# Two fused layers with per-sequence adapters and top-2 routed low-rank experts

A Trainium2 kernel in raw Bass, and a series of changes to it. Each change is traced through the code, then its result is given.

For each of two layers the tensor engine multiplies tiles of `w0` with `ext` to form the folded weights `p_hl`, then four chunks of 512 token columns pass through those weights, the per-sequence adapters and the gated experts. Most operands are split into a high half by a scalar copy and a low half by a vector subtract, and a product is made of three matmuls. The sync engine issues the DMAs, GpSimd rebuilds the residual in `out_st`, and the vector engine computes the gates and adds each output tile in `finish`. Several SBUF buffers share bytes, and `ps` is used by bank: 0 to 5 for products, `S_BANK` 6 and `H_BANK` 7. Hand-placed semaphores with running counts order all of it, across chunks and across layers.

## The inputs

The reference program's inputs, by name, type and shape:

~~~text
x: float32 [8, 256, 1024]
itok_B_1_7: int32 [8]
itok_B_6_15: int32 [8]
L0_cond_weight: float32 [1024, 1024]
L0_cond_bias: float32 [1024]
L0_cond_lora_a_weights: float32 [8, 16, 1024]
L0_cond_lora_b_weights: float32 [8, 1024, 16]
L0_cond_scaling_factors: float32 [8]
L0_ffn_W_base: float32 [1024, 1024]
L0_ffn_b_base: float32 [1024]
L0_ffn_W_router: float32 [8, 1024]
L0_ffn_lora_A: float32 [8, 16, 1024]
L0_ffn_lora_B: float32 [8, 1024, 16]
L1_cond_base_weight: float32 [1024, 1024]
L1_cond_base_bias: float32 [1024]
L1_cond_lora_A_w: float32 [32, 16, 1024]
L1_cond_lora_B_w: float32 [32, 1024, 16]
L1_ffn_base_W: float32 [1024, 1024]
L1_ffn_router_W: float32 [8, 1024]
L1_ffn_lora_A: float32 [8, 1024, 16]
L1_ffn_lora_B: float32 [8, 16, 1024]
~~~

## The kernel

This version passes the check below.

~~~python
from contextlib import ExitStack
import concourse.bass as bass
from concourse import mybir
LAYERS = 2
D = 1024
P = 128
KT = D // P
BATCH, SEQ = 8, 256
T = BATCH * SEQ
CH = 512
NCH = T // CH
BPC = CH // SEQ
TT = CH // P
R = 16
NE = 8
ER = NE * R
EXT = D + ER + NE
OB = ((0, 388), (388, 388), (776, 384))
NOB = len(OB)
RT = KT + 1
UNITS = RT * NOB
K_ORDER = (5, 6, 7, 4, 0, 1, 2, 3)
LOW = BPC * R
ONES_ROW = 3 * LOW
STACK = ONES_ROW + 2
SROWS = STACK + NE
SLOTS = 4
GROUPS = ((0, 1, 2), (3, 4, 5), (6, 7))
CHAIN = 12
def fused_layers(nc, xT, w0, ext, lb, a_tab, b_tab, scale_tab, ids, b0, b1, ident, smask, iota, rtail, out):
    f32, f32r = mybir.dt.float32, mybir.dt.float32r
    ALU = mybir.AluOpType
    ACT = mybir.ActivationFunctionType
    ds = bass.ds
    ctx = ExitStack()
    with ctx:
        sem_names = (
            "d_ids d_const d_w0a d_w0b d_lb d_adapt_a d_b d_scale d_b0 d_b1 d_bw d_stack d_bias_rows "
            "w0_hi w0_lo e_hi e_lo lb_hi lb_lo p_hi p_lo acc_zero acc_half acc_done bias_r_done bias_hi bias_lo bwr_done router_cols "
            "scale_one mul_done zero_cols "
            "pe_unit pe_brow pe_bias pe_s pe_h pe_logit pe_gate pe_out pe_xfree "
            "sx_done low_hi low_lo h_done shi_done slo_done gap_done exp_done gate_done hg_done hg_hi hg_lo "
            "x_hi x_lo resid_done out_done dve_step"
        ).split()
        S = {n: ctx.enter_context(nc.semaphore(n)) for n in sem_names}
        d_w0 = [S["d_w0a"], S["d_w0b"]]
        d_e = [ctx.enter_context(nc.semaphore(f"d_e{k}")) for k in range(KT)]
        d_x = [ctx.enter_context(nc.semaphore(f"d_x{i}")) for i in range(SLOTS)]
        d_out = [ctx.enter_context(nc.semaphore(f"d_out{i}")) for i in range(SLOTS)]
        base = -(-nc.sbuf_base // 64) * 64
        at = [base]
        def place(name, shape, dt, offset=None):
            size = 4
            for n in shape[1:]:
                size *= n
            if offset is None:
                offset = at[0]
                at[0] += -(-size // 32) * 32
            return nc.alloc_sbuf_tensor_at(name, shape, dt, offset=offset)
        E_TILE = 2 * EXT * 4
        e_at = at[0]
        e_hl = place("e_hl", [P, KT, 2, EXT], f32r)
        e_raw = place("e_raw", [P, KT, 2, EXT], f32, e_at)
        x_hl = place("x_hl", [P, KT, 2, CH], f32r, e_at)
        lb_hl = place("lb_hl", [P, 2, D], f32r, e_at + 4 * E_TILE)
        lb_raw = place("lb_raw", [P, 2, D], f32, e_at + 4 * E_TILE)
        w0_at = at[0]
        w0_hl = place("w0_hl", [P, 2, 2, D], f32r)
        w0_raw = place("w0_raw", [P, 2, 2, D], f32, w0_at)
        bias_hl = place("bias_hl", [1, 2, EXT], f32r, w0_at)
        p_hl = place("p_hl", [P, KT, 2, EXT], f32r)
        s_hl = place("s_hl", [P, KT, 2, SROWS], f32r)
        a_raw = place("a_raw", [P, BATCH, KT, R], f32)
        stack = place("stack", [STACK, D + ER], f32r)
        out_at = at[0]
        out_st = place("out_st", [P, SLOTS, CH], f32)
        acc = place("acc", [P, EXT], f32, out_at)
        x_at = at[0]
        x_st = place("x_st", [P, SLOTS, CH], f32)
        b_raw = place("b_raw", [P, BATCH, KT, R], f32, x_at)
        misc_at = at[0]
        h_sb = place("h_sb", [P, CH], f32)
        hg_at = at[0]
        hg = place("hg", [P, CH], f32)
        gates = place("gates", [P, TT, ER], f32, hg_at)
        hg_hl = place("hg_hl", [P, 2, CH], f32r)
        sx = place("sx", [SROWS, CH], f32)
        low_mv = place("low_mv", [STACK, CH], f32r)
        bw_st = place("bw_st", [P, NOB, 2, OB[0][1]], f32r, misc_at)
        ident_sb = place("ident_sb", [P, P], f32)
        iota_sb = place("iota_sb", [P, TT, NE], f32)
        smask_sb = place("smask_sb", [SROWS, BPC + 1], f32)
        ones_sb = place("ones_sb", [P, 1], f32)
        scale_sb = place("scale_sb", [SROWS, BATCH], f32)
        mul_sb = place("mul_sb", [SROWS, BATCH], f32)
        rlog = place("rlog", [SROWS, NE], f32)
        bwr = place("bwr", [P, NE], f32)
        bias_r = place("bias_r", [1, NE], f32)
        b0_sb = place("b0_sb", [P, KT], f32)
        ids_sb = place("ids_sb", [1, LAYERS * BATCH], mybir.dt.int32)
        lg = place("lg", [P, TT, NE], f32)
        top = place("top", [P, TT, 8], f32)
        top_i = place("top_i", [P, TT, 8], mybir.dt.uint32)
        top_f = place("top_f", [P, TT, 8], f32)
        gap = place("gap", [P, TT, 1], f32)
        ex = place("ex", [P, TT, 1], f32)
        den = place("den", [P, TT, 1], f32)
        wa = place("wa", [P, TT, 1], f32)
        wb = place("wb", [P, TT, 1], f32)
        ma = place("ma", [P, TT, NE], f32)
        mb = place("mb", [P, TT, NE], f32)
        assert at[0] <= nc.sbuf_usable_end, at[0] - nc.sbuf_usable_end
        ps = ctx.enter_context(nc.psum_tensor("ps", [P, 8, 512], f32))
        S_BANK, H_BANK = 6, 7
        x1 = nc.dram_tensor("x1_scratch", (D, T), f32, kind="Internal").ap()
        bw_dram = nc.dram_tensor("bw_scratch", (LAYERS, P, 2, EXT), f32, kind="Internal").ap()
        bwr_dram = nc.dram_tensor("bwr_scratch", (LAYERS, P, NE), f32, kind="Internal").ap()
        src_of, dst_of = (xT, x1), (x1, out)
        def x_after(k):
            return ((k + 1) * 2 * CH * 4 - 1) // E_TILE + 1
        def by_tile(v):
            return v.rearrange("p (k b r) -> p k b r", k=KT, b=BATCH)
        block = ctx.enter_context(nc.Block())
        @block.sync
        def _(sp):
            def load_first(l):
                if l:
                    sp.wait_ge(S["pe_unit"], UNITS * l)
                    sp.wait_ge(S["d_bias_rows"], 48 * l)
                sp.dma_start(w0_raw[:, 0, 1, :], w0[l, 0]).then_inc(d_w0[0], 16)
                for k in K_ORDER[:3]:
                    sp.dma_start(e_raw[:, k, 1, :], ext[l, k * P:(k + 1) * P, :]).then_inc(d_e[k], 16)
            def load_fold(l):
                for k in K_ORDER[3:]:
                    if l and k == 4:
                        sp.wait_ge(S["pe_out"], KT * NCH * l)
                    if l and k == K_ORDER[4]:
                        sp.wait_ge(S["pe_xfree"], KT * NCH * l)
                        sp.wait_ge(S["resid_done"], KT * NCH * l)
                    sp.dma_start(e_raw[:, k, 1, :], ext[l, k * P:(k + 1) * P, :]).then_inc(d_e[k], 16)
                sp.dma_start(w0_raw[:, 1, 1, :], w0[l, 1]).then_inc(d_w0[1], 16)
                if l == 0:
                    for dst, src in ((ident_sb, ident), (iota_sb, iota), (smask_sb, smask), (rlog, rtail)):
                        sp.dma_start(dst[:], src).then_inc(S["d_const"], 16)
                sp.dma_start(b0_sb[:], b0[l]).then_inc(S["d_b0"], 16)
                sp.wait_ge(S["acc_zero"], l + 1)
                sp.dma_start(acc[0:1, :], b1[l]).then_inc(S["d_b1"], 16)
                if l == 0:
                    sp.wait_ge(S["d_ids"], 16)
                first, count = ((0, 8), (8, 32))[l]
                who = [sp.value_load(ids_sb[0:1, BATCH * l + b:BATCH * l + b + 1], min_val=0, max_val=count - 1)
                       for b in range(BATCH)]
                a_l, b_l, s_l = (tab[first:first + count] for tab in (a_tab, b_tab, scale_tab))
                sp.wait_ge(S["scale_one"], l + 1)
                if l:
                    sp.wait_ge(S["slo_done"], NCH * l)
                    sp.wait_ge(S["x_lo"], KT * NCH * l)
                for b in range(BATCH):
                    sp.dma_start(a_raw[:, b:b + 1, :, :].rearrange("p o k r -> p (o k r)"),
                                 a_l[ds(who[b], 1)].rearrange("o p n -> (o p) n")).then_inc(S["d_adapt_a"], 16)
                    sp.dma_start(scale_sb[0:ONES_ROW, b:b + 1],
                                 s_l[ds(who[b], 1)].broadcast_to([ONES_ROW, 1])).then_inc(S["d_scale"], 16)
                for b in range(BATCH):
                    sp.dma_start(b_raw[:, b:b + 1, :, :].rearrange("p o k r -> p (o k r)"),
                                 b_l[ds(who[b], 1)].rearrange("o p n -> (o p) n")).then_inc(S["d_b"], 16)
            def load_rows(l):
                with sp.Fori(0, (KT - 2) // 2) as pair:
                    for odd in range(2):
                        sp.wait_ge(S["pe_unit"], pair * (2 * NOB) + (UNITS * l + (1 + odd) * NOB))
                        sp.dma_start(w0_raw[:, odd, 1, :],
                                     w0[l, ds(pair * 2 + (2 + odd), 1)].rearrange("o p n -> (o p) n")
                                     ).then_inc(d_w0[odd], 16)
            def load_x(l, g, c, ks):
                for k in ks:
                    if not (isinstance(g, int) and g * KT + k < SLOTS):
                        sp.wait_ge(S["x_lo"], g * KT + (k - SLOTS + 1))
                    sp.dma_start(x_st[:, k % SLOTS, :],
                                 src_of[l][k * P:(k + 1) * P, ds(c * CH, CH)]).then_inc(d_x[k % SLOTS], 16)
            def store(l, g, c, ms):
                for m in ms:
                    sp.wait_ge(S["out_done"], g * KT + (m + 1))
                    sp.dma_start(dst_of[l][m * P:(m + 1) * P, ds(c * CH, CH)],
                                 out_st[:, m % SLOTS, :]).then_inc(d_out[m % SLOTS], 16)
            def load_stack(l, c):
                for i, hl in enumerate((0, 1, 0)):
                    sp.dma_start(stack[i * LOW:(i + 1) * LOW, :].bitcast(f32),
                                 bw_dram[l, ds(c * LOW, LOW), hl, 0:D + ER]).then_inc(S["d_stack"], 16)
                sp.dma_start(rlog[0:LOW, :], bwr_dram[l, ds(c * LOW, LOW), :]).then_inc(S["d_stack"], 16)
            sp.dma_start(ids_sb[:], ids).then_inc(S["d_ids"], 16)
            load_first(0)
            for l in range(LAYERS):
                g0 = NCH * l
                load_fold(l)
                load_rows(l)
                sp.wait_ge(S["w0_lo"], RT * (l + 1))
                if l:
                    for s in range(SLOTS):
                        sp.wait_ge(d_out[s], 16 * (KT // SLOTS) * NCH * l)
                load_x(l, g0, 0, range(SLOTS))
                load_x(l, g0, 0, range(SLOTS, KT))
                sp.wait_ge(S["pe_brow"], (KT - 1) * l + 5)
                sp.wait_ge(S["acc_done"], KT * l + 5)
                sp.dma_start(lb_raw[:, 1, :], lb[l]).then_inc(S["d_lb"], 16)
                for ob, (o, n) in enumerate(OB):
                    sp.wait_ge(S["p_lo"], UNITS * l + KT * NOB + ob + 1)
                    sp.dma_start(bw_dram[l, :, :, o:o + n], bw_st[:, ob, :, 0:n].bitcast(f32)).then_inc(S["d_bw"], 16)
                sp.wait_ge(S["bwr_done"], l + 1)
                sp.dma_start(bwr_dram[l], bwr[:]).then_inc(S["d_bw"], 16)
                sp.wait_ge(S["bias_r_done"], l + 1)
                sp.wait_ge(S["bias_lo"], NOB * (l + 1))
                for hl in range(2):
                    sp.dma_start(stack[ONES_ROW + hl:ONES_ROW + hl + 1, :].bitcast(f32),
                                 bias_hl[:, hl, 0:D + ER].bitcast(f32)).then_inc(S["d_bias_rows"], 16)
                sp.dma_start(rlog[ONES_ROW:ONES_ROW + 1, :], bias_r[:]).then_inc(S["d_bias_rows"], 16)
                sp.wait_ge(S["d_bw"], 64 * (l + 1))
                load_stack(l, 0)
                def chunk(c, last):
                    g = c + g0
                    if last and l + 1 < LAYERS:
                        load_first(l + 1)
                    if not last:
                        load_x(l, g + 1, c + 1, range(SLOTS))
                    store(l, g, c, range(6))
                    if not last:
                        load_x(l, g + 1, c + 1, range(SLOTS, KT))
                        sp.wait_ge(S["pe_out"], g * KT + KT)
                        load_stack(l, c + 1)
                    store(l, g, c, range(6, KT))
                with sp.Fori(0, NCH - 1) as c:
                    chunk(c, False)
                chunk(NCH - 1, True)
            for s in range(SLOTS):
                sp.wait_ge(d_out[s], 16 * (KT // SLOTS) * NCH * LAYERS)
        @block.tensor
        def _(pe):
            def split_product(dst, w_hi, w_lo, m_hi, m_lo, start, stop):
                nc.tensor.matmul(dst, w_hi, m_hi, start=start, stop=False)
                nc.tensor.matmul(dst, w_hi, m_lo, start=False, stop=False)
                return nc.tensor.matmul(dst, w_lo, m_hi, start=False, stop=stop)
            def fold_unit(buf, bank, k, ob, start, stop):
                o, n = OB[ob]
                w = [w0_hl[:, buf, hl, k * P:(k + 1) * P] for hl in range(2)]
                return split_product(ps[:, bank, 0:n], w[0], w[1], e_hl[:, k, 0, o:o + n], e_hl[:, k, 1, o:o + n],
                                     start, stop)
            def row_tile(l, rt, odd, reused):
                pe.wait_ge(S["w0_lo"], rt + (RT * l + 1))
                for ob in range(NOB):
                    if reused:
                        pe.wait_ge(S["p_lo"], rt * NOB + (UNITS * l + ob - 2 * NOB + 1))
                    for i, k in enumerate(K_ORDER):
                        last = fold_unit(odd, odd * NOB + ob, k, ob, i == 0, i == KT - 1)
                    last.then_inc(S["pe_unit"], 1)
            for l in range(LAYERS):
                pe.wait_ge(S["w0_lo"], RT * l + 1)
                if l:
                    pe.wait_ge(S["out_done"], KT * NCH * l)
                for i, k in enumerate(K_ORDER):
                    pe.wait_ge(S["e_lo"], KT * l + i + 1)
                    for ob in range(NOB):
                        last = fold_unit(0, ob, k, ob, i == 0, i == KT - 1)
                        if i == KT - 1:
                            last.then_inc(S["pe_unit"], 1)
                row_tile(l, 1, 1, False)
                with pe.Fori(0, (KT - 2) // 2) as pair:
                    row_tile(l, pair * 2 + 2, 0, True)
                    row_tile(l, pair * 2 + 3, 1, True)
                pe.wait_ge(S["w0_lo"], RT * (l + 1))
                pe.wait_ge(S["p_lo"], UNITS * l + 7 * NOB)
                for k in range(KT):
                    for ob in range(NOB):
                        last = fold_unit(0, ob, k, ob, k == 0, k == KT - 1)
                        if k == KT - 1:
                            last.then_inc(S["pe_unit"], 1)
                    if k < KT - 1:
                        last.then_inc(S["pe_brow"], 1)
                pe.wait_ge(S["acc_done"], KT * (l + 1))
                pe.wait_ge(S["p_lo"], UNITS * l + KT * NOB)
                for ob, (o, n) in enumerate(OB):
                    nc.tensor.matmul(ps[0:1, NOB + ob, 0:n], ones_sb[:], acc[:, o:o + n],
                                     start=True, stop=True).then_inc(S["pe_bias"], 1)
                pe.wait_ge(S["router_cols"], l + 1)
                with pe.Fori(0, NCH) as c:
                    g = c + NCH * l
                    pe.wait_ge(S["slo_done"], g + 1)
                    pe.wait_ge(S["hg_done"], g)
                    for k in range(KT):
                        pe.wait_ge(S["x_lo"], g * KT + (k + 1))
                        last = split_product(ps[0:SROWS, S_BANK, :], s_hl[:, k, 0, :], s_hl[:, k, 1, :],
                                             x_hl[:, k, 0, :], x_hl[:, k, 1, :], k == 0, k == KT - 1)
                    last.then_inc(S["pe_s"], 1)
                    pe.wait_ge(S["h_done"], g)
                    for k in range(KT):
                        split_product(ps[:, H_BANK, :], p_hl[:, k, 0, D:D + ER], p_hl[:, k, 1, D:D + ER],
                                      x_hl[:, k, 0, :], x_hl[:, k, 1, :], k == 0, False)
                    pe.wait_ge(S["low_lo"], g + 1)
                    pe.wait_ge(S["d_stack"], g * 64 + 64)
                    pe.wait_ge(S["d_bias_rows"], 48 * (l + 1))
                    nc.tensor.matmul(ps[:, H_BANK, :], stack[:, D:D + ER], low_mv[:], start=False,
                                     stop=True).then_inc(S["pe_h"], 1)
                    for t in range(TT):
                        last = nc.tensor.matmul(ps[:, S_BANK, t * NE:(t + 1) * NE], sx[:, t * P:(t + 1) * P],
                                                rlog[:], start=True, stop=True)
                    last.then_inc(S["pe_logit"], 1)
                    def main(group, freeing):
                        for k in range(KT):
                            for m in group:
                                last = split_product(ps[:, m % 6, :], p_hl[:, k, 0, m * P:(m + 1) * P],
                                                     p_hl[:, k, 1, m * P:(m + 1) * P],
                                                     x_hl[:, k, 0, :], x_hl[:, k, 1, :], k == 0, False)
                            if freeing:
                                last.then_inc(S["pe_xfree"], 1)
                    def low_and_experts(group):
                        for m in group:
                            cols = slice(m * P, (m + 1) * P)
                            nc.tensor.matmul(ps[:, m % 6, :], stack[:, cols], low_mv[:], start=False, stop=False)
                            split_product(ps[:, m % 6, :], lb_hl[:, 0, cols], lb_hl[:, 1, cols],
                                          hg_hl[:, 0, :], hg_hl[:, 1, :], False, True).then_inc(S["pe_out"], 1)
                    pe.wait_ge(S["out_done"], g * KT)
                    pe.wait_ge(S["p_lo"], UNITS * (l + 1))
                    main(GROUPS[0], False)
                    pe.wait_ge(S["gate_done"], g + 1)
                    for t in range(TT):
                        last = nc.tensor.matmul(ps[:, S_BANK, t * P:(t + 1) * P],
                                                gates[:, t, :],
                                                ident_sb[:], start=True, stop=True)
                    last.then_inc(S["pe_gate"], 1)
                    pe.wait_ge(S["bias_lo"], NOB * (l + 1))
                    main(GROUPS[1], False)
                    pe.wait_ge(S["hg_lo"], g + 1)
                    pe.wait_ge(S["lb_lo"], l + 1)
                    low_and_experts(GROUPS[0])
                    low_and_experts(GROUPS[1])
                    pe.wait_ge(S["out_done"], g * KT + 2)
                    main(GROUPS[2], True)
                    low_and_experts(GROUPS[2])
        @block.scalar
        def _(act):
            def w0_split(l, buf, loads):
                act.wait_ge(d_w0[buf], loads)
                nc.scalar.copy(w0_hl[:, buf, 0, :], w0_raw[:, buf, 1, :]).then_inc(S["w0_hi"], 1)
            def e_split(l, i):
                k = K_ORDER[i]
                act.wait_ge(d_e[k], 16 * (l + 1))
                nc.scalar.copy(e_hl[:, k, 0, :], e_raw[:, k, 1, :]).then_inc(S["e_hi"], 1)
            def first(l):
                w0_split(l, 0, 16 * (KT // 2) * l + 16)
                for i in range(3):
                    e_split(l, i)
            def p_evac(l, rt, odd):
                for ob, (o, n) in enumerate(OB):
                    act.wait_ge(S["pe_unit"], rt * NOB + (UNITS * l + ob + 1))
                    act.reg_add(act_idle, act_idle, 1)
                    nc.scalar.copy(p_hl[:, ds(rt, 1), 0, o:o + n],
                                   ps[:, odd * NOB + ob, 0:n].unsqueeze(1)).then_inc(S["p_hi"], 1)
            def step(l, rt, odd):
                p_evac(l, rt, odd)
                w0_split(l, odd, rt * 8 + (16 * (KT // 2) * l + (24 if odd else 32)))
            act_idle = act.alloc_register("act_idle")
            act.reg_mov(act_idle, 0)
            first(0)
            for l in range(LAYERS):
                for i in range(3, KT):
                    e_split(l, i)
                w0_split(l, 1, 16 * (KT // 2) * l + 16)
                act.wait_ge(S["d_const"], 64)
                act.wait_ge(S["d_adapt_a"], 16 * BATCH * (l + 1))
                if l:
                    act.wait_ge(S["pe_s"], NCH * l)
                else:
                    act.wait_ge(S["zero_cols"], 1)
                def s_split(b):
                    for i in range(3):
                        last = nc.scalar.copy(
                            s_hl[:, :, 0, i * LOW:(i + 1) * LOW].rearrange("p k (j r) -> p k j r", j=BPC),
                            a_raw[:, ds(b, BPC), :, :].rearrange("p j k r -> p k j r"))
                    last.then_inc(S["shi_done"], 1)
                s_split(0)
                step(l, 0, 0)
                step(l, 1, 1)
                with act.Fori(0, 2) as pair:
                    step(l, pair * 2 + 2, 0)
                    step(l, pair * 2 + 3, 1)
                p_evac(l, KT - 2, 0)
                act.wait_ge(S["d_b"], 16 * BATCH * (l + 1))
                nc.scalar.copy(by_tile(w0_hl[:, 0, 0, :]),
                               b_raw[:].rearrange("p b k r -> p k b r")).then_inc(S["w0_hi"], 1)
                p_evac(l, KT - 1, 1)
                def x_split(g, k, fresh):
                    act.wait_ge(d_x[k % SLOTS], g * (16 * KT // SLOTS) + 16 * (k // SLOTS + 1))
                    if fresh:
                        act.wait_ge(S["pe_brow"], (KT - 1) * l + x_after(k))
                        act.wait_ge(S["acc_done"], KT * l + x_after(k))
                    else:
                        act.wait_ge(S["pe_xfree"], (g - 1) * KT + (k + 1))
                        act.wait_ge(S["resid_done"], (g - 1) * KT + (k + 1))
                    nc.scalar.copy(x_hl[:, k, 0, :], x_st[:, k % SLOTS, :]).then_inc(S["x_hi"], 1)
                for k in range(KT):
                    x_split(NCH * l, k, True)
                for ob, (o, n) in enumerate(OB):
                    act.wait_ge(S["pe_unit"], UNITS * l + KT * NOB + ob + 1)
                    nc.scalar.copy(bw_st[:, ob, 0, 0:n], ps[:, ob, 0:n]).then_inc(S["p_hi"], 1)
                act.wait_ge(S["pe_unit"], UNITS * (l + 1))
                for ob, (o, n) in enumerate(OB):
                    act.wait_ge(S["pe_bias"], NOB * l + ob + 1)
                    nc.scalar.copy(bias_hl[:, 0, o:o + n], ps[0:1, NOB + ob, 0:n]).then_inc(S["bias_hi"], 1)
                act.wait_ge(S["d_lb"], 16 * (l + 1))
                nc.scalar.copy(lb_hl[:, 0, :], lb_raw[:, 1, :]).then_inc(S["lb_hi"], 1)
                def chunk(c, last):
                    g = c + NCH * l
                    act.wait_ge(S["sx_done"], g + 1)
                    nc.scalar.copy(low_mv[:], sx[0:STACK, :]).then_inc(S["low_hi"], 1)
                    if not last:
                        s_split(c * BPC + BPC)
                    act.wait_ge(S["pe_h"], g + 1)
                    nc.scalar.copy(h_sb[:], ps[:, H_BANK, :]).then_inc(S["h_done"], 1)
                    act.wait_ge(S["gap_done"], g + 1)
                    nc.scalar.activation(ex[:], gap[:], ACT.Exp).then_inc(S["exp_done"], 1)
                    act.wait_ge(S["hg_done"], g + 1)
                    nc.scalar.copy(hg_hl[:, 0, :], hg[:]).then_inc(S["hg_hi"], 1)
                    if not last:
                        for k in range(KT):
                            x_split(g + 1, k, False)
                with act.Fori(0, NCH - 1) as c:
                    chunk(c, False)
                chunk(NCH - 1, True)
                if l + 1 < LAYERS:
                    first(l + 1)
        @block.vector
        def _(dve):
            def sub(dst, a, b):
                return nc.vector.tensor_tensor(dst, a, b, ALU.subtract)
            def w0_split(l, rt, buf):
                dve.wait_ge(S["w0_hi"], rt + (RT * l + 1))
                sub(w0_hl[:, buf, 1, :], w0_raw[:, buf, 1, :],
                    w0_hl[:, buf, 0, :].bitcast(f32)).then_inc(S["w0_lo"], 1)
            def e_split(l, i):
                k = K_ORDER[i]
                dve.wait_ge(S["e_hi"], KT * l + i + 1)
                sub(e_hl[:, k, 1, :], e_raw[:, k, 1, :], e_hl[:, k, 0, :].bitcast(f32)).then_inc(S["e_lo"], 1)
            def first(l):
                w0_split(l, 0, 0)
                for i in range(3):
                    e_split(l, i)
            def acc_row(l, k):
                for hl in range(2):
                    if hl:
                        dve.wait_ge(S["acc_half"], k + (KT * l + 1))
                    else:
                        dve.wait_ge(S["acc_done"], k + KT * l)
                    ins = nc.vector.scalar_tensor_tensor(
                        acc[:].unsqueeze(1), e_hl[:, ds(k, 1), hl, :].bitcast(f32), b0_sb[:, ds(k, 1)],
                        acc[:].unsqueeze(1), op0=ALU.mult, op1=ALU.add)
                    ins.then_inc(S["acc_done" if hl else "acc_half"], 1)
            def p_evac(l, rt, odd):
                for ob, (o, n) in enumerate(OB):
                    dve.wait_ge(S["p_hi"], rt * NOB + (UNITS * l + ob + 1))
                    sub(p_hl[:, ds(rt, 1), 1, o:o + n], ps[:, odd * NOB + ob, 0:n].unsqueeze(1),
                        p_hl[:, ds(rt, 1), 0, o:o + n].bitcast(f32)).then_inc(S["p_lo"], 1)
            def step(l, rt, odd):
                acc_row(l, rt - 1)
                p_evac(l, rt, odd)
                w0_split(l, rt + 2, odd)
            nc.vector.memset(ones_sb[:], 1.0)
            nc.vector.memset(s_hl[:].bitcast(f32), 0.0).then_inc(S["zero_cols"], 1)
            nc.vector.memset(scale_sb[:], 1.0).then_inc(S["scale_one"], 1)
            first(0)
            for l in range(LAYERS):
                for i in range(3, KT):
                    e_split(l, i)
                w0_split(l, 1, 1)
                def s_split(g, b):
                    dve.wait_ge(S["shi_done"], g + 1)
                    for i in range(3):
                        v = [s_hl[:, :, hl, i * LOW:(i + 1) * LOW].rearrange("p k (j r) -> p k j r", j=BPC)
                             for hl in range(2)]
                        last = sub(v[1], a_raw[:, ds(b, BPC), :, :].rearrange("p j k r -> p k j r"),
                                   v[0].bitcast(f32))
                    last.then_inc(S["slo_done"], 1)
                s_split(NCH * l, 0)
                dve.wait_ge(S["d_const"], 64)
                dve.wait_ge(S["d_scale"], 16 * BATCH * (l + 1))
                for j in range(BPC):
                    last = nc.vector.tensor_scalar(
                        mul_sb[:].rearrange("p (c j) -> p c j", j=BPC)[:, :, j],
                        scale_sb[:].rearrange("p (c j) -> p c j", j=BPC)[:, :, j],
                        smask_sb[:, j:j + 1], None, ALU.mult)
                last.then_inc(S["mul_done"], 1)
                if l == 0:
                    dve.wait_ge(S["mul_done"], 1)
                    nc.vector.memset(scale_sb[:], 1.0).then_inc(S["scale_one"], 1)
                dve.wait_ge(S["d_b0"], 16 * (l + 1))
                dve.wait_ge(S["d_b1"], 16 * (l + 1))
                dve.wait_ge(S["e_lo"], KT * (l + 1))
                p_evac(l, 0, 0)
                w0_split(l, 2, 0)
                step(l, 1, 1)
                with dve.Fori(0, 2) as pair:
                    step(l, pair * 2 + 2, 0)
                    step(l, pair * 2 + 3, 1)
                acc_row(l, KT - 3)
                p_evac(l, KT - 2, 0)
                dve.wait_ge(S["w0_hi"], RT * (l + 1))
                sub(by_tile(w0_hl[:, 0, 1, :]), b_raw[:].rearrange("p b k r -> p k b r"),
                    by_tile(w0_hl[:, 0, 0, :]).bitcast(f32)).then_inc(S["w0_lo"], 1)
                acc_row(l, KT - 2)
                p_evac(l, KT - 1, 1)
                dve.wait_ge(S["p_lo"], UNITS * l + KT * NOB)
                nc.vector.tensor_copy(s_hl[:, :, :, STACK:SROWS],
                                      p_hl[:, :, :, D + ER:EXT]).then_inc(S["router_cols"], 1)
                acc_row(l, KT - 1)
                def x_split(g, k):
                    dve.wait_ge(S["x_hi"], g * KT + (k + 1))
                    sub(x_hl[:, k, 1, :], x_st[:, k % SLOTS, :],
                        x_hl[:, k, 0, :].bitcast(f32)).then_inc(S["x_lo"], 1)
                for k in range(KT):
                    x_split(NCH * l, k)
                for ob, (o, n) in enumerate(OB):
                    dve.wait_ge(S["p_hi"], UNITS * l + KT * NOB + ob + 1)
                    sub(bw_st[:, ob, 1, 0:n], ps[:, ob, 0:n],
                        bw_st[:, ob, 0, 0:n].bitcast(f32)).then_inc(S["p_lo"], 1)
                n = OB[-1][1]
                nc.vector.tensor_copy(bwr[:], ps[:, NOB - 1, n - NE:n]).then_inc(S["bwr_done"], 1)
                for ob, (o, n) in enumerate(OB):
                    dve.wait_ge(S["bias_hi"], NOB * l + ob + 1)
                    sub(bias_hl[:, 1, o:o + n], ps[0:1, NOB + ob, 0:n],
                        bias_hl[:, 0, o:o + n].bitcast(f32)).then_inc(S["bias_lo"], 1)
                nc.vector.tensor_copy(bias_r[:], ps[0:1, 2 * NOB - 1, n - NE:n]).then_inc(S["bias_r_done"], 1)
                dve.wait_ge(S["lb_hi"], l + 1)
                sub(lb_hl[:, 1, :], lb_raw[:, 1, :], lb_hl[:, 0, :].bitcast(f32)).then_inc(S["lb_lo"], 1)
                dve.wait_ge(S["d_bw"], 64 * (l + 1))
                dve.wait_ge(S["mul_done"], l + 1)
                def chunk(c, last):
                    g = c + NCH * l
                    count = [0]
                    def chain(ins, wait=True):
                        ins.then_inc(S["dve_step"], 1)
                        count[0] += 1
                        if wait:
                            dve.wait_ge(S["dve_step"], g * CHAIN + count[0])
                    dve.wait_ge(S["pe_s"], g + 1)
                    for j in range(BPC):
                        ins = nc.vector.tensor_scalar(
                            sx[:, j * SEQ:(j + 1) * SEQ], ps[0:SROWS, S_BANK, j * SEQ:(j + 1) * SEQ],
                            mul_sb[:, ds(c * BPC + j, 1)], smask_sb[:, BPC:BPC + 1], ALU.mult, ALU.add)
                    ins.then_inc(S["sx_done"], 1)
                    dve.wait_ge(S["low_hi"], g + 1)
                    third = slice(2 * LOW, 3 * LOW)
                    sub(low_mv[third, :], sx[third, :], low_mv[third, :].bitcast(f32)).then_inc(S["low_lo"], 1)
                    if not last:
                        s_split(g + 1, c * BPC + BPC)
                    dve.wait_ge(S["pe_logit"], g + 1)
                    chain(nc.vector.tensor_copy(lg[:].rearrange("p t e -> p (t e)"), ps[:, S_BANK, 0:TT * NE]))
                    nc.vector.memset(gap[:], 0.0)
                    for t in range(TT):
                        ins = nc.vector.max(top[:, t, :], lg[:, t, :])
                    chain(ins)
                    sub(gap[:], top[:, :, 1:2], top[:, :, 0:1]).then_inc(S["gap_done"], 1)
                    for t in range(TT):
                        ins = nc.vector.max_index(top_i[:, t, :], top[:, t, :], lg[:, t, :])
                    chain(ins)
                    chain(nc.vector.tensor_copy(top_f[:], top_i[:]))
                    chain(nc.vector.tensor_tensor(ma[:], iota_sb[:], top_f[:, :, 0:1].broadcast_to([P, TT, NE]),
                                                  ALU.is_equal), False)
                    chain(nc.vector.tensor_tensor(mb[:], iota_sb[:], top_f[:, :, 1:2].broadcast_to([P, TT, NE]),
                                                  ALU.is_equal), False)
                    dve.wait_ge(S["exp_done"], g + 1)
                    chain(nc.vector.tensor_scalar(den[:], ex[:], 1.0, None, ALU.add))
                    chain(nc.vector.reciprocal(wb[:], den[:]))
                    chain(nc.vector.tensor_scalar(wa[:], wb[:], 2.0, None, ALU.mult))
                    chain(nc.vector.tensor_tensor(den[:], ex[:], wa[:], ALU.mult))
                    chain(nc.vector.tensor_tensor(ma[:], ma[:], wa[:].broadcast_to([P, TT, NE]), ALU.mult), False)
                    chain(nc.vector.tensor_tensor(mb[:], mb[:], den[:].broadcast_to([P, TT, NE]), ALU.mult))
                    nc.vector.tensor_tensor(gates[:].rearrange("p t (e r) -> p (t e) r", r=R),
                                            *(m[:].rearrange("p t e -> p (t e)").unsqueeze(2)
                                              .broadcast_to([P, TT * NE, R]) for m in (ma, mb)),
                                            ALU.add).then_inc(S["gate_done"], 1)
                    dve.wait_ge(S["h_done"], g + 1)
                    dve.wait_ge(S["pe_gate"], g + 1)
                    nc.vector.tensor_tensor(hg[:], ps[:, S_BANK, :], h_sb[:], ALU.mult).then_inc(S["hg_done"], 1)
                    dve.wait_ge(S["hg_hi"], g + 1)
                    sub(hg_hl[:, 1, :], hg[:], hg_hl[:, 0, :].bitcast(f32)).then_inc(S["hg_lo"], 1)
                    assert count[0] == CHAIN
                    def finish(ms):
                        for m in ms:
                            dve.wait_ge(S["pe_out"], g * KT + (m + 1))
                            dve.wait_ge(S["resid_done"], g * KT + (m + 1))
                            nc.vector.tensor_tensor(out_st[:, m % SLOTS, :], ps[:, m % 6, :],
                                                    out_st[:, m % SLOTS, :], ALU.add).then_inc(S["out_done"], 1)
                    finish(range(6))
                    if not last:
                        for k in range(KT):
                            x_split(g + 1, k)
                    elif l + 1 < LAYERS:
                        first(l + 1)
                    finish(range(6, KT))
                with dve.Fori(0, NCH - 1) as c:
                    chunk(c, False)
                chunk(NCH - 1, True)
        @block.gpsimd
        def _(pool):
            for l in range(LAYERS):
                if l:
                    for s in range(SLOTS):
                        pool.wait_ge(d_out[s], 16 * (KT // SLOTS) * NCH * l)
                nc.gpsimd.memset(acc[:], 0.0).then_inc(S["acc_zero"], 1)
                pool.wait_ge(S["pe_bias"], NOB * (l + 1))
                with pool.Fori(0, NCH) as c:
                    g = c + NCH * l
                    for m in range(KT):
                        pool.wait_ge(S["x_lo"], g * KT + (m + 1))
                        pool.wait_ge(d_out[m % SLOTS], g * (16 * KT // SLOTS) + 16 * (m // SLOTS))
                        nc.gpsimd.tensor_tensor(out_st[:, m % SLOTS, :], x_hl[:, m, 0, :].bitcast(f32),
                                                x_hl[:, m, 1, :].bitcast(f32), ALU.add).then_inc(S["resid_done"], 1)
def kernel(**inputs):
    import numpy as np
    import concourse.bacc as bacc
    from concourse.bass_utils import run_bass_kernel_spmd
    a = {k: np.asarray(v) for k, v in inputs.items()}
    rows = np.arange(SROWS)
    router = rows >= STACK
    low = rows < ONES_ROW
    smask = np.stack([np.where(low, rows % LOW // R == j, router) for j in range(BPC)]
                     + [~low & ~router], 1).astype(np.float32)
    rtail = np.zeros((SROWS, NE), np.float32)
    rtail[STACK:] = np.eye(NE)
    def tiles(w):
        return w.reshape(KT, P, KT, P).transpose(2, 1, 0, 3).reshape(KT, P, D)
    def per_adapter(w):
        return w.reshape(-1, KT, P, R).transpose(0, 2, 1, 3).reshape(-1, P, KT * R)
    def extended(w, la, wr):
        return np.concatenate([w.T, la, wr.T], 1)
    arrays = {
        "xT": a["x"].reshape(T, D).T,
        "w0": np.stack([tiles(a["L0_cond_weight"]), tiles(a["L1_cond_base_weight"])]),
        "ext": np.stack([
            extended(a["L0_ffn_W_base"], a["L0_ffn_lora_A"].reshape(ER, D).T, a["L0_ffn_W_router"]),
            extended(a["L1_ffn_base_W"], a["L1_ffn_lora_A"].transpose(1, 0, 2).reshape(D, ER), a["L1_ffn_router_W"]),
        ]),
        "lb": np.stack([a["L0_ffn_lora_B"].transpose(0, 2, 1).reshape(ER, D), a["L1_ffn_lora_B"].reshape(ER, D)]),
        "a_tab": np.concatenate([per_adapter(a["L0_cond_lora_a_weights"].transpose(0, 2, 1)),
                                 per_adapter(a["L1_cond_lora_A_w"].transpose(0, 2, 1))]),
        "b_tab": np.concatenate([per_adapter(a["L0_cond_lora_b_weights"]), per_adapter(a["L1_cond_lora_B_w"])]),
        "scale_tab": np.concatenate([a["L0_cond_scaling_factors"], np.ones(32, np.float32)])[:, None],
        "ids": np.concatenate([a["itok_B_1_7"], a["itok_B_6_15"]])[None],
        "b0": np.stack([a["L0_cond_bias"], a["L1_cond_base_bias"]]).reshape(LAYERS, KT, P).transpose(0, 2, 1),
        "b1": np.stack([np.concatenate([a["L0_ffn_b_base"], np.zeros(EXT - D, np.float32)]),
                        np.zeros(EXT, np.float32)])[:, None],
        "ident": np.eye(P, dtype=np.float32),
        "smask": smask,
        "iota": np.broadcast_to(np.arange(NE, dtype=np.float32), (P, TT, NE)),
        "rtail": rtail,
    }
    arrays = {f"in_{k}": np.ascontiguousarray(v) for k, v in arrays.items()}
    nc = bacc.Bacc("TRN2", target_bir_lowering=False, num_devices=1)
    args = {k[3:]: nc.dram_tensor(k, v.shape, mybir.dt.from_np(v.dtype), kind="ExternalInput").ap()
            for k, v in arrays.items()}
    args["out"] = nc.dram_tensor("out_T", (D, T), mybir.dt.float32, kind="ExternalOutput").ap()
    fused_layers(nc, **args)
    r = run_bass_kernel_spmd(nc, [arrays], core_ids=[0])
    return r.results[0]["out_T"].T.reshape(BATCH, SEQ, D)
~~~

## The check

Each version is built for the chip and then run in the instruction-level simulator with its race detector on. The run must end, and the outputs must be finite and agree with the reference within bounds. A version can fail by a data race (a PSUM bank conflict among them), a semaphore race, a deadlock, NaN or inf, wrong values, a read of memory that it has not written, or a refusal by the build. The simulator fills memory that was never written with NaN and refuses most reads of bytes that still belong to an earlier tile.

## Change 1, to the kernel above

~~~diff
--- before.py
+++ after.py
@@ -24,6 +24,7 @@
 ONES_ROW = 3 * LOW
 STACK = ONES_ROW + 2
 SROWS = STACK + NE
+FREE = 1
 SLOTS = 4
 GROUPS = ((0, 1, 2), (3, 4, 5), (6, 7))
 CHAIN = 12
@@ -178,7 +179,7 @@
                                  src_of[l][k * P:(k + 1) * P, ds(c * CH, CH)]).then_inc(d_x[k % SLOTS], 16)
             def store(l, g, c, ms):
                 for m in ms:
-                    sp.wait_ge(S["out_done"], g * KT + (m + 1))
+                    sp.wait_ge(S["out_done"], g * KT + (m + 1 + FREE))
                     sp.dma_start(dst_of[l][m * P:(m + 1) * P, ds(c * CH, CH)],
                                  out_st[:, m % SLOTS, :]).then_inc(d_out[m % SLOTS], 16)
             def load_stack(l, c):
@@ -186,6 +187,8 @@
                     sp.dma_start(stack[i * LOW:(i + 1) * LOW, :].bitcast(f32),
                                  bw_dram[l, ds(c * LOW, LOW), hl, 0:D + ER]).then_inc(S["d_stack"], 16)
                 sp.dma_start(rlog[0:LOW, :], bwr_dram[l, ds(c * LOW, LOW), :]).then_inc(S["d_stack"], 16)
+            for s in range(SLOTS):
+                sp.sem_inc(d_out[s], 16)
             sp.dma_start(ids_sb[:], ids).then_inc(S["d_ids"], 16)
             load_first(0)
             for l in range(LAYERS):
@@ -195,7 +198,7 @@
                 sp.wait_ge(S["w0_lo"], RT * (l + 1))
                 if l:
                     for s in range(SLOTS):
-                        sp.wait_ge(d_out[s], 16 * (KT // SLOTS) * NCH * l)
+                        sp.wait_ge(d_out[s], 16 * (KT // SLOTS) * NCH * l + 16)
                 load_x(l, g0, 0, range(SLOTS))
                 load_x(l, g0, 0, range(SLOTS, KT))
                 sp.wait_ge(S["pe_brow"], (KT - 1) * l + 5)
@@ -230,7 +233,7 @@
                     chunk(c, False)
                 chunk(NCH - 1, True)
             for s in range(SLOTS):
-                sp.wait_ge(d_out[s], 16 * (KT // SLOTS) * NCH * LAYERS)
+                sp.wait_ge(d_out[s], 16 * (KT // SLOTS) * NCH * LAYERS + 16)
         @block.tensor
         def _(pe):
             def split_product(dst, w_hi, w_lo, m_hi, m_lo, start, stop):
@@ -253,7 +256,7 @@
             for l in range(LAYERS):
                 pe.wait_ge(S["w0_lo"], RT * l + 1)
                 if l:
-                    pe.wait_ge(S["out_done"], KT * NCH * l)
+                    pe.wait_ge(S["out_done"], KT * NCH * l + FREE)
                 for i, k in enumerate(K_ORDER):
                     pe.wait_ge(S["e_lo"], KT * l + i + 1)
                     for ob in range(NOB):
@@ -282,7 +285,7 @@
                 with pe.Fori(0, NCH) as c:
                     g = c + NCH * l
                     pe.wait_ge(S["slo_done"], g + 1)
-                    pe.wait_ge(S["hg_done"], g)
+                    pe.wait_ge(S["hg_done"], g + FREE)
                     for k in range(KT):
                         pe.wait_ge(S["x_lo"], g * KT + (k + 1))
                         last = split_product(ps[0:SROWS, S_BANK, :], s_hl[:, k, 0, :], s_hl[:, k, 1, :],
@@ -330,7 +333,7 @@
                     pe.wait_ge(S["lb_lo"], l + 1)
                     low_and_experts(GROUPS[0])
                     low_and_experts(GROUPS[1])
-                    pe.wait_ge(S["out_done"], g * KT + 2)
+                    pe.wait_ge(S["out_done"], g * KT + (2 + FREE))
                     main(GROUPS[2], True)
                     low_and_experts(GROUPS[2])
         @block.scalar
@@ -355,6 +358,7 @@
             def step(l, rt, odd):
                 p_evac(l, rt, odd)
                 w0_split(l, odd, rt * 8 + (16 * (KT // 2) * l + (24 if odd else 32)))
+            act.sem_inc(S["h_done"], FREE)
             act_idle = act.alloc_register("act_idle")
             act.reg_mov(act_idle, 0)
             first(0)
@@ -415,7 +419,7 @@
                     nc.scalar.copy(h_sb[:], ps[:, H_BANK, :]).then_inc(S["h_done"], 1)
                     act.wait_ge(S["gap_done"], g + 1)
                     nc.scalar.activation(ex[:], gap[:], ACT.Exp).then_inc(S["exp_done"], 1)
-                    act.wait_ge(S["hg_done"], g + 1)
+                    act.wait_ge(S["hg_done"], g + (1 + FREE))
                     nc.scalar.copy(hg_hl[:, 0, :], hg[:]).then_inc(S["hg_hi"], 1)
                     if not last:
                         for k in range(KT):
@@ -445,7 +449,7 @@
                 for hl in range(2):
                     if hl:
                         dve.wait_ge(S["acc_half"], k + (KT * l + 1))
-                    else:
+                    elif not (isinstance(k, int) and k + KT * l == 0):
                         dve.wait_ge(S["acc_done"], k + KT * l)
                     ins = nc.vector.scalar_tensor_tensor(
                         acc[:].unsqueeze(1), e_hl[:, ds(k, 1), hl, :].bitcast(f32), b0_sb[:, ds(k, 1)],
@@ -460,6 +464,8 @@
                 acc_row(l, rt - 1)
                 p_evac(l, rt, odd)
                 w0_split(l, rt + 2, odd)
+            dve.sem_inc(S["hg_done"], FREE)
+            dve.sem_inc(S["out_done"], FREE)
             nc.vector.memset(ones_sb[:], 1.0)
             nc.vector.memset(s_hl[:].bitcast(f32), 0.0).then_inc(S["zero_cols"], 1)
             nc.vector.memset(scale_sb[:], 1.0).then_inc(S["scale_one"], 1)
@@ -574,7 +580,7 @@
                                             *(m[:].rearrange("p t e -> p (t e)").unsqueeze(2)
                                               .broadcast_to([P, TT * NE, R]) for m in (ma, mb)),
                                             ALU.add).then_inc(S["gate_done"], 1)
-                    dve.wait_ge(S["h_done"], g + 1)
+                    dve.wait_ge(S["h_done"], g + (1 + FREE))
                     dve.wait_ge(S["pe_gate"], g + 1)
                     nc.vector.tensor_tensor(hg[:], ps[:, S_BANK, :], h_sb[:], ALU.mult).then_inc(S["hg_done"], 1)
                     dve.wait_ge(S["hg_hi"], g + 1)
@@ -601,14 +607,14 @@
             for l in range(LAYERS):
                 if l:
                     for s in range(SLOTS):
-                        pool.wait_ge(d_out[s], 16 * (KT // SLOTS) * NCH * l)
+                        pool.wait_ge(d_out[s], 16 * (KT // SLOTS) * NCH * l + 16)
                 nc.gpsimd.memset(acc[:], 0.0).then_inc(S["acc_zero"], 1)
                 pool.wait_ge(S["pe_bias"], NOB * (l + 1))
                 with pool.Fori(0, NCH) as c:
                     g = c + NCH * l
                     for m in range(KT):
                         pool.wait_ge(S["x_lo"], g * KT + (m + 1))
-                        pool.wait_ge(d_out[m % SLOTS], g * (16 * KT // SLOTS) + 16 * (m // SLOTS))
+                        pool.wait_ge(d_out[m % SLOTS], g * (16 * KT // SLOTS) + 16 * (m // SLOTS) + 16)
                         nc.gpsimd.tensor_tensor(out_st[:, m % SLOTS, :], x_hl[:, m, 0, :].bitcast(f32),
                                                 x_hl[:, m, 1, :].bitcast(f32), ALU.add).then_inc(S["resid_done"], 1)
 def kernel(**inputs):
~~~

The change starts `hg_done`, `out_done` and `h_done` at one and each `d_out` at 16, raises most of their waits to match, and skips one `acc_done` wait for zero. Two things are to be checked: whether the tensor engine overwrites `H_BANK` only after the previous chunk's `h_sb` copy, and whether `main(GROUPS[0])` overwrites its banks only after the previous chunk's `finish` has read them.

In chunk `g` the tensor engine waits on `hg_done` at `g + FREE` before its `S_BANK` products, which precede its `H_BANK` writes. One count is the starting one, so `g` products into `hg` are done. Chunk `g - 1`'s stood behind `dve.wait_ge(S["h_done"], g + (1 + FREE))`, there `g + 1`: the starting count and `g` copies into `h_sb`. The unraised `pe.wait_ge(S["h_done"], g)` is one short, yet the copy is already ordered.

`main(GROUPS[0])` writes banks 0 to 2, and `finish` reads bank 1 last, at `m` 7. `pe.wait_ge(S["out_done"], g * KT)` now covers one addition fewer and misses that read. Ahead of it stands `pe.wait_ge(S["low_lo"], g + 1)`. That count comes from a vector `sub` issued after chunk `g - 1`'s `finish(range(6, KT))`, with a scalar round trip through `sx_done` and `low_hi` between. The Trainium skill's "PSUM — Partial Sum Buffer" page gives the vector queue as strict FIFO, so bank 1 has been read. The skipped `acc_done` wait asked for zero.

Verdict: it passes the check.

Result: the version passed the check.

## Change 2, on top of change 1

~~~diff
--- before.py
+++ after.py
@@ -291,7 +291,7 @@
                         last = split_product(ps[0:SROWS, S_BANK, :], s_hl[:, k, 0, :], s_hl[:, k, 1, :],
                                              x_hl[:, k, 0, :], x_hl[:, k, 1, :], k == 0, k == KT - 1)
                     last.then_inc(S["pe_s"], 1)
-                    pe.wait_ge(S["h_done"], g)
+                    pe.wait_ge(S["h_done"], g + FREE)
                     for k in range(KT):
                         split_product(ps[:, H_BANK, :], p_hl[:, k, 0, D:D + ER], p_hl[:, k, 1, D:D + ER],
                                       x_hl[:, k, 0, :], x_hl[:, k, 1, :], k == 0, False)
@@ -318,7 +318,7 @@
                             nc.tensor.matmul(ps[:, m % 6, :], stack[:, cols], low_mv[:], start=False, stop=False)
                             split_product(ps[:, m % 6, :], lb_hl[:, 0, cols], lb_hl[:, 1, cols],
                                           hg_hl[:, 0, :], hg_hl[:, 1, :], False, True).then_inc(S["pe_out"], 1)
-                    pe.wait_ge(S["out_done"], g * KT)
+                    pe.wait_ge(S["out_done"], g * KT + FREE)
                     pe.wait_ge(S["p_lo"], UNITS * (l + 1))
                     main(GROUPS[0], False)
                     pe.wait_ge(S["gate_done"], g + 1)
@@ -419,7 +419,7 @@
                     nc.scalar.copy(h_sb[:], ps[:, H_BANK, :]).then_inc(S["h_done"], 1)
                     act.wait_ge(S["gap_done"], g + 1)
                     nc.scalar.activation(ex[:], gap[:], ACT.Exp).then_inc(S["exp_done"], 1)
-                    act.wait_ge(S["hg_done"], g + (1 + FREE))
+                    act.wait_ge(S["hg_done"], g + 1)
                     nc.scalar.copy(hg_hl[:, 0, :], hg[:]).then_inc(S["hg_hi"], 1)
                     if not last:
                         for k in range(KT):
@@ -449,7 +449,7 @@
                 for hl in range(2):
                     if hl:
                         dve.wait_ge(S["acc_half"], k + (KT * l + 1))
-                    elif not (isinstance(k, int) and k + KT * l == 0):
+                    else:
                         dve.wait_ge(S["acc_done"], k + KT * l)
                     ins = nc.vector.scalar_tensor_tensor(
                         acc[:].unsqueeze(1), e_hl[:, ds(k, 1), hl, :].bitcast(f32), b0_sb[:, ds(k, 1)],
~~~

The change adds `FREE` to the tensor engine's `h_done` and `out_done` waits, drops it from the scalar engine's `hg_done` wait, and restores the unconditional `acc_done` wait. Two things are to be checked: whether `main(GROUPS[0])` overwrites its banks only after the previous chunk's `finish` has read them, and whether the scalar copy into `hg_hl` reads `hg` only after the current chunk's product is written.

`out_done` starts at 1 and rises by `KT`, 8, per chunk. `pe.wait_ge(S["out_done"], g * KT + FREE)` therefore asks for the starting count and all `g * 8` additions of the earlier chunks, including the reads of bank 0 at `m` 6 and bank 1 at `m` 7. `main(GROUPS[0])` overwrites its banks after them.

`dve.sem_inc(S["hg_done"], FREE)` runs at the head of the vector stream. In chunk 0 the scalar wait `g + 1` is 1, so the starting count alone meets it, and the copy from `hg` goes right behind `Exp`. The product into `hg` is still ahead: it follows `exp_done`, six `chain` steps, the `gates` write and `pe_gate`.

`hg` lies 2,048 bytes past `misc_at`, after `h_sb`. `bw_st` starts at `misc_at` and spans 3 × 2 × 388 × 4 = 9,312 bytes, so it covers `hg`, and the layer's setup filled it. The scalar engine reads bytes that still belong to `bw_st`; on a chip `hg_hl` would take folded-weight data. The restored `acc_done` wait asks for zero and changes nothing.

Verdict: it reads memory that it has not written, or goes out of bounds.

Result: the version read memory that it had not written, or went out of bounds.

~~~text
RuntimeError: Attempt to read data for sbuf tensor hg_66 (id: 23) accessed memory that's potentially conflicting with
  - bw_st_71 (line 60, 
~~~

## Change 3, on top of change 1

~~~diff
--- before.py
+++ after.py
@@ -256,7 +256,7 @@
             for l in range(LAYERS):
                 pe.wait_ge(S["w0_lo"], RT * l + 1)
                 if l:
-                    pe.wait_ge(S["out_done"], KT * NCH * l + FREE)
+                    pe.wait_ge(S["out_done"], KT * NCH * l)
                 for i, k in enumerate(K_ORDER):
                     pe.wait_ge(S["e_lo"], KT * l + i + 1)
                     for ob in range(NOB):
@@ -285,13 +285,13 @@
                 with pe.Fori(0, NCH) as c:
                     g = c + NCH * l
                     pe.wait_ge(S["slo_done"], g + 1)
-                    pe.wait_ge(S["hg_done"], g + FREE)
+                    pe.wait_ge(S["hg_done"], g)
                     for k in range(KT):
                         pe.wait_ge(S["x_lo"], g * KT + (k + 1))
                         last = split_product(ps[0:SROWS, S_BANK, :], s_hl[:, k, 0, :], s_hl[:, k, 1, :],
                                              x_hl[:, k, 0, :], x_hl[:, k, 1, :], k == 0, k == KT - 1)
                     last.then_inc(S["pe_s"], 1)
-                    pe.wait_ge(S["h_done"], g)
+                    pe.wait_ge(S["h_done"], g + FREE)
                     for k in range(KT):
                         split_product(ps[:, H_BANK, :], p_hl[:, k, 0, D:D + ER], p_hl[:, k, 1, D:D + ER],
                                       x_hl[:, k, 0, :], x_hl[:, k, 1, :], k == 0, False)
@@ -318,7 +318,7 @@
                             nc.tensor.matmul(ps[:, m % 6, :], stack[:, cols], low_mv[:], start=False, stop=False)
                             split_product(ps[:, m % 6, :], lb_hl[:, 0, cols], lb_hl[:, 1, cols],
                                           hg_hl[:, 0, :], hg_hl[:, 1, :], False, True).then_inc(S["pe_out"], 1)
-                    pe.wait_ge(S["out_done"], g * KT)
+                    pe.wait_ge(S["out_done"], g * KT + FREE)
                     pe.wait_ge(S["p_lo"], UNITS * (l + 1))
                     main(GROUPS[0], False)
                     pe.wait_ge(S["gate_done"], g + 1)
~~~

The change drops `FREE` from the tensor engine's layer-start `out_done` wait and its `hg_done` wait, and adds it to its `h_done` and per-chunk `out_done` waits. Two things are to be checked: whether layer 1's first `fold_unit` writes follow layer 0's last `finish` read of bank 1, and whether `S_BANK` is overwritten only after the previous chunk's `hg` product has read it.

Layer 0 makes `KT * NCH` = 32 additions in `finish`, and `out_done` starts at 1. The wait `KT * NCH * l` is 32 in layer 1, met by the starting count and 31 additions. The 32nd, `m` 7 of chunk 3, reads `ps[:, m % 6, :]`, bank 1. The tensor engine's other waits there, `w0_lo` at 10 and `e_lo` at 9 to 11, are served by `first(l + 1)`, which the vector engine issues before `finish(range(6, KT))`. So `fold_unit` with `ob` 1 can write bank 1 for `k` 5, 6 and 7 while that addition reads it. The Trainium skill's "PSUM — Partial Sum Buffer" page makes this an unarbitrated collision.

For `S_BANK`, `hg_done` at `g` now proves `g - 1` products. The tensor engine has already passed the previous chunk's `hg_lo` wait, and that count follows `hg_hi`, whose scalar copy waited on `hg_done` at `g + (1 + FREE)` for that chunk's product. `S_BANK` is safe; bank 1 is raced at the layer boundary.

Verdict: it fails with a data race.

Result: the version failed with a data race.

~~~text
PsumBankConflict: PSUM bank conflict (core 0): DVE READ(ps) and the earlier PE WRITE(ps) both use PSUM bank 1, partitions 0-31, and nothing orders them: the earlier instruction is PE instruction #1790 and engine DVE is only synchronized with PE instructions through #1775. Two engines may not access one 2048-byte PSUM bank within the same 32-partition quadrant at the same time, reads included and whether or not their bytes overlap (here partitions 0-127 on PE and 0-127 on DVE): the bank is one single-ported RAM per partition and the hardware does not arbitrate. On trn2 the NEFF runs to completion and NRT reports TRAINIUM_NC_ERROR_TYPE_PSUM_COLLISION (NRT_EXEC_COMPLETED_WITH_ERR, code 1004), a colliding read can return corrupted data and a colliding Activation or DVE write is mostly dropped; measured for every pairing of a PE write, an Activation read or write and a DVE read or write in one block, clean across quadrants and across banks. Order the two with a semaphore wait, or put them on different banks. (neuron-cc's scheduler fences such pairs, in a pass concourse does not run; Tile serializes the accesses to each PSUM bank.)
[cut]
~~~
